# A change to a kernel

A Trainium2 kernel in raw Bass. Each change is traced through the code before it is run; then its result is given, and at the end why.

## The inputs

From the reference program:

~~~python
kernel_name = 'mk_adj_resnorm_d2_adj_r2_de5e19'
_drawn_inputs = setup_inputs
def setup_inputs(seed: int=0):
    np.random.seed(seed)
    _w = jnp.asarray
    def _rec_inputs():
        import jax
        import jax.numpy as jnp
        _gk = jax.random.key(seed)
        x = -9.806e-05 + 1 * jax.random.normal(jax.random.fold_in(_gk, 1), (2048, 64), jnp.float32)
        _a = jax.random.bernoulli(jax.random.fold_in(_gk, 2), 0.000976562, (2048, 2048))
        _af = _a.astype(jnp.float32)
        adj = _af
        return (x, adj)
    x, adj = _rec_inputs()
    def _L0_gnn_setup():
        import jax, jax.numpy as jnp
        import numpy as np
        N, D_IN, D_OUT = (4096, 64, 64)
        MAX_NEIGH = 100
        DECAY = 0.5
        key = jax.random.key(seed)
        k1, k2, k3, k4 = jax.random.split(key, 4)
        stdv = 1.0 / np.sqrt(D_OUT)
        inputs = {'input': jax.random.normal(k1, (N, D_IN), dtype=jnp.float32), 'adj': jax.random.randint(k2, (N, N), 0, 2).astype(jnp.float32), 'weight': jax.random.uniform(k3, (D_IN, D_OUT), minval=-stdv, maxval=stdv, dtype=jnp.float32), 'bias': jax.random.uniform(k4, (D_OUT,), minval=-stdv, maxval=stdv, dtype=jnp.float32)}
        return inputs
    _L0_gnn_all = _L0_gnn_setup()
    _L0_gnn_in = {k: v for k, v in _L0_gnn_all.items() if k in ('weight', 'bias')}
    del _L0_gnn_all
    def _L1_gnn_setup():
        import jax, jax.numpy as jnp
        import numpy as np
        N, D_IN, D_OUT = (8192, 64, 64)
        AVG_DEG = 32.0
        L2_EPS = 1e-12
        key = jax.random.key(seed)
        kx, ka, kw, kb = jax.random.split(key, 4)
        X = jax.random.normal(kx, (N, D_IN), dtype=jnp.float32)
        adj = (jax.random.uniform(ka, (N, N)) < AVG_DEG / N).astype(jnp.float32)
        bound = 1.0 / np.sqrt(2 * D_IN)
        W = jax.random.uniform(kw, (2 * D_IN, D_OUT), dtype=jnp.float32, minval=-bound, maxval=bound)
        b = jax.random.uniform(kb, (D_OUT,), dtype=jnp.float32, minval=-bound, maxval=bound)
        return {'X': X, 'adj': adj, 'W': W, 'b': b}
    _L1_gnn_all = _L1_gnn_setup()
    _L1_gnn_in = {k: v for k, v in _L1_gnn_all.items() if k in ('W', 'b')}
    del _L1_gnn_all
    return {'x': x, 'adj': adj, 'L0_gnn_weight': _L0_gnn_in['weight'], 'L0_gnn_bias': _L0_gnn_in['bias'], 'L1_gnn_W': _L1_gnn_in['W'], 'L1_gnn_b': _L1_gnn_in['b']}
def setup_inputs(seed=0):
    import zlib
    import numpy as np
    out = dict(_drawn_inputs(seed))
    spreads = {}
    factors = {'L1_gnn_b': 3.942}
    for name, (base, spread) in spreads.items():
        noise = np.random.default_rng([zlib.crc32(name.encode()), seed]).standard_normal(out[name].shape)
        drawn = base * np.exp(spread * noise) if base else spread * noise
        out[name] = jnp.asarray(drawn.astype(out[name].dtype))
    for name, factor in factors.items():
        out[name] = (out[name] * factor).astype(out[name].dtype)
    return out
~~~

## The kernel

This version passes the check below. Parts that the changes do not touch are left out, as marked.

~~~python
from contextlib import ExitStack
import concourse.bass as bass
from concourse import mybir
P = 128
N, D = 2048, 64
NB = N // P
PARTS = 3
PD = PARTS * D
CH = 512
RT = CH // P
PAIRS = N // (2 * CH)
QB = 4
UNITS = 2 * NB // QB
RING = 8
WRING = 4
LAG = 3
PT = 2 * RT
SECOND = NB
FINISH = SECOND + LAG + 1
TS = 256
NEIGH = 100
EXP1 = 128
LN_EPS = 1e-5
SS_MIN = 1e-24
GENERAL_STEPS = (12, 20)
SUP_SCALE = 2.0 ** (127 - NEIGH)
LAYER1 = [(0, 0), (0, 1), (1, 0), (0, 2), (0, 3), (1, 1), (0, 4), (1, 2), (0, 5), (1, 3), (1, 4), (1, 5)]
LAST = 1
ALU = mybir.AluOpType
ACT = mybir.ActivationFunctionType
AX_X = mybir.AxisListType.X
F32 = mybir.dt.float32
BF16 = mybir.dt.bfloat16
I16 = mybir.dt.int16
I32 = mybir.dt.int32
def build(nc, x, adj, w0, b0, w1, b1, out):
    with ExitStack() as ctx:
        def sb(name, shape, dt):
            return ctx.enter_context(nc.sbuf_tensor(name, shape, dt))
        def psum(name, shape, dt):
            return ctx.enter_context(nc.psum_tensor(name, shape, dt))
        def sem(name):
            return ctx.enter_context(nc.semaphore(name))
# ... lines 44 to 46 left out
        xs = sb("xs", [P, NB, D], F32)
        xb = sb("xb", [P, NB, D], F32)
        xT = sb("xT", [P, NB // 2, P], F32)
        sup32 = sb("sup32", [P, NB, D], F32)
        left32 = sb("left32", [P, NB, D], F32)
        sup = sb("sup", [P, NB, PD], BF16)
        x1 = sb("x1", [P, NB, D], F32)
        x1T = sb("x1T", [P, PT // 2, P], F32)
        yu = sb("yu", [P, NB, 2, D], F32)
        ysp = sb("ysp", [P, NB, PD + 2], BF16)
# ... lines 57 to 60 left out
        wd0 = sb("wd0", [P, 2, D], F32)
        wd1 = sb("wd1", [P, 2, 2, D], F32)
        b0row = sb("b0row", [P, D], F32)
        b1row = sb("b1row", [P, D], F32)
        t0 = sb("t0", [P, 2 * PT, D], F32)
# ... lines 66 to 68 left out
        root = sb("root", [P, 2, 2 * PT], F32)
        small = sb("small", [P, 4, 2 * PT], F32)
        outs = sb("outs", [P, NB, D], F32)
# ... lines 72 to 75 left out
        weighted = sb("weighted", [P, 1], I32)
        def over_stage(k):
            return stage[:, k, :, :].rearrange("p r n -> p (r n)")
# ... lines 79 to 84 left out
        tmp = psum("tmp", [P, 2, CH], F32)
# ... lines 86 to 88 left out
        x_loaded = [sem(f"x_loaded{h}") for h in range(2)]
        w0_loaded = sem("w0_loaded")
        par_loaded = sem("par_loaded")
        adj_loaded = [sem(f"adj_loaded{i}") for i in range(RING)]
        wd_zeroed = sem("wd_zeroed")
        zeroed = sem("zeroed")
        ident32_ready = sem("ident32_ready")
        consts = sem("consts")
        xT_done = sem("xT_done")
        xT_ready = sem("xT_ready")
        sup_done = sem("sup_done")
        sup_steps = sem("sup_steps")
        sup_left = sem("sup_left")
        biased = sem("biased")
        scaled = sem("scaled")
        added = sem("added")
        squared = sem("squared")
        normed = sem("normed")
        summed = sem("summed")
        centred = sem("centred")
        spreads = sem("spreads")
        sup_ready = sem("sup_ready")
        tmp_full = sem("tmp_full")
        tmp_read = sem("tmp_read")
        cnt_done = [sem(f"cnt_done{i}") for i in range(2)]
        w_ready = [sem(f"w_ready{i}") for i in range(2)]
        w_used = [sem(f"w_used{i}") for i in range(2)]
        acc_read = sem("acc_read")
        x1_ready = sem("x1_ready")
        y_ready = sem("y_ready")
# ... lines 119 to 140 left out
        stored = sem("stored")
        groups = [(p, NB // 2 - 1 - k, c) for p in range(PAIRS) for k in range(NB // 2) for c in range(2)]
        fills = []
        for i, g in enumerate(groups):
            if i == FINISH + 5:
                fills += [("x1T", 0)]
            if i == FINISH + 6:
                fills += [("yu", 0, 0), ("yu", 0, 1)]
            fills.append(("adj", g))
        fills += [("x1T", 1), ("yu", 1, 0), ("yu", 1, 1)]
        fills += [("odd",)]
        number = {f: i for i, f in enumerate(fills)}
        def unit(p, bp, c):
            return p * UNITS + (NB // QB - 1 - bp // 2) * 2 + c
        def nth(p, b):
            return p * NB + NB - 1 - b
        x_v = x.rearrange("(t p) d -> p t d", p=P)
        out_v = out.rearrange("(t p) d -> p t d", p=P)
        adj_v = adj.rearrange("(c r p) (q n) -> c q p r n", r=RT, p=P, n=QB * P)
        block = ctx.enter_context(nc.Block())
        @block.sync
        def _(sp):
            for h in (1, 0):
                sp.dma_start(xs[:, h * PT:(h + 1) * PT, :], x_v[:, h * PT:(h + 1) * PT, :]).then_inc(x_loaded[h], 16)
            for p in range(PAIRS):
                for q in range(NB // QB):
                    for c in range(2):
                        u = p * UNITS + 2 * q + c
                        if u >= RING:
                            v = u - RING
                            old = (v // UNITS, 2 * (NB // QB - 1 - v % UNITS // 2), v % 2)
                            sp.wait_ge(tmp_full, number[("adj", old)] + 1)
                            sp.wait_ge(looked, groups.index(old) + 1)
                        sp.dma_start(stage[:, u % RING, :, :],
                                     adj_v[2 * p + c, NB // QB - 1 - q]).then_inc(adj_loaded[u % RING], 16)
            for g in range(2):
                sp.wait_ge(out_ready, g + 1)
                sp.dma_start(out_v[:, g * PT:(g + 1) * PT, :],
                             outs[:, g * PT:(g + 1) * PT, :]).then_inc(stored, 16)
            sp.wait_ge(stored, 32)
            sp.wait_ge(weighted_ready, 1)
            with sp.If(sp.value_load(weighted[0:1, 0:1]) > 0):
                sp.wait_ge(g_start, 1)
                for layer in range(2):
                    with sp.Fori(0, NB) as t:
                        n = t + layer * NB
                        sp.wait_ge(g_done, n + 1)
                        sp.dma_start(g_adj, adj[bass.ds(t * P, P), :]).then_inc(g_loaded, 16)
                        if layer == 1:
                            sp.wait_ge(g_done, n + 2)
                            sp.dma_start(out[bass.ds(t * P, P), :], outs[:, 0, :]).then_inc(g_stored, 16)
                sp.wait_ge(g_stored, 16 * (NB + 1))
        @block.gpsimd
        def _(pool):
            nc.gpsimd.memset(ident32[:], 0.0).then_inc(zeroed, 1)
            nc.gpsimd.memset(ident16[:], 0.0).then_inc(zeroed, 1)
            nc.gpsimd.memset(suffix[:], -float(EXP1)).then_inc(zeroed, 1)
            nc.gpsimd.memset(rest[:], -float(EXP1)).then_inc(zeroed, 1)
            def select(t, op, fill, s=1):
                return nc.gpsimd.affine_select(out=t[:, :], in_=t[:, :], compare_op=op, fill=fill, base=0,
                                               pattern=[[-s, P]], channel_multiplier=s)
            pool.wait_ge(zeroed, 4)
            select(ident32, ALU.not_equal, 1.0).then_inc(ident32_ready, 1)
            select(ident16, ALU.not_equal, 1.0).then_inc(consts, 1)
            pool.wait_ge(consts, 1)
            select(suffix, ALU.is_ge, 0.0).then_inc(consts, 1)
            select(rest, ALU.is_ge, 0.0, -1).then_inc(consts, 1)
            pool.wait_ge(consts, 3)
            select(suffix, ALU.not_equal, float(EXP1 * NEIGH)).then_inc(consts, 1)
            select(rest, ALU.not_equal, -float(EXP1 * (NEIGH + 1))).then_inc(consts, 1)
            nc.gpsimd.memset(ysp[:, :, PD:PD + 2], 1.0).then_inc(consts, 1)
            for p in range(PAIRS):
                for c in range(2):
                    pool.wait_ge(cnt_done[c], (p + 1) * NB)
                for b in range(p * PT, (p + 1) * PT):
                    d = adjT[:, b, b * P:(b + 1) * P]
                    nc.gpsimd.tensor_tensor(d, d, ident16[:, :], ALU.add).then_inc(diag_ready, 1)
                pool.wait_ge(tmp_read, number[("yu", p, 1)] + 1)
                u = yu[:, p * PT:(p + 1) * PT, 1, :]
                nc.gpsimd.tensor_tensor(u, u, b1row[:, :].unsqueeze(1).to_broadcast([P, PT, D]),
                                        ALU.add).then_inc(biased, 1)
            pool.wait_ge(biased, PAIRS)
            for g, step in LAYER1:
                v = slice(PT * g, PT * g + PT)
                if step == 0:
                    pool.wait_ge(scaled, g + 1)
                    nc.gpsimd.tensor_tensor(t0[:, v, :], t0[:, v, :], yu[:, v, 1, :], ALU.add).then_inc(added, 1)
                if step == 2 and g < LAST:
                    pool.wait_ge(normed, g + 1)
                    nc.gpsimd.tensor_tensor(t0[:, v, :], t0[:, v, :], x1[:, v, :], ALU.add).then_inc(summed, 1)
        @block.scalar
        def _(act):
            act.wait_ge(wd_zeroed, 2)
            for h in range(2):
                act.dma_start(wd0[h * D:(h + 1) * D, h, :], w0).then_inc(w0_loaded, 16)
            act.dma_start(b0row[:, :], b0.partition_broadcast(P)).then_inc(par_loaded, 16)
            act.dma_start(b1row[:, :], b1.partition_broadcast(P)).then_inc(par_loaded, 16)
            for h in range(2):
                act.dma_start(wd1[h * D:(h + 1) * D, h, 0, :], w1[D:2 * D, :]).then_inc(par_loaded, 16)
                act.dma_start(wd1[h * D:(h + 1) * D, h, 1, :], w1[0:D, :]).then_inc(par_loaded, 16)
            for k, h in enumerate((1, 0)):
                act.wait_ge(xT_done, k + 1)
                nc.scalar.copy(xT[:, 4 * h:4 * h + 4, :],
                               acc[:, 2 * h:2 * h + 2, :].rearrange("p a (b n) -> p (a b) n", n=P)).then_inc(xT_ready, 1)
            for k, h in enumerate((1, 0)):
                v = slice(h * PT, (h + 1) * PT)
                act.wait_ge(sup_done, k + 1)
                nc.scalar.activation(sup32[:, v, :], acc[:, 4 + 2 * h:6 + 2 * h, :].rearrange("p a (b d) -> p (a b) d", d=D),
                                     ACT.Copy, scale=SUP_SCALE).then_inc(sup_steps, 1)
                act.wait_ge(sup_steps, 3 * k + 1)
                nc.scalar.copy(sup[:, v, 0:D], sup32[:, v, :]).then_inc(sup_steps, 1)
                act.wait_ge(sup_left, k + 1)
                nc.scalar.copy(sup[:, v, D:2 * D], left32[:, v, :]).then_inc(sup_steps, 1)
            def take_root(n, k, v):
                act.wait_ge(to_root, n + 1)
                nc.scalar.activation(root[:, k, v], var[:, k, v], ACT.Sqrt).then_inc(rooted, 1)
            for p in range(PAIRS):
                for b in reversed(range(NB)):
                    for c in range(2):
                        n = nth(p, b)
                        act.wait_ge(cnt_done[c], n + 1)
                        if n >= WRING:
                            act.wait_ge(w_used[c], n - WRING + 1)
                        nc.scalar.activation(wts[:, c, b % WRING, :].bitcast(I16), cnt[:, c, :],
                                             ACT.Relu).then_inc(w_ready[c], 1)
                    if p == 1 and b == NB - 3 - LAG:
                        take_root(0, 0, slice(0, PT))
            take_root(1, 0, slice(0, PT))
            n = 2
            for g, step in LAYER1:
                v = slice(PT * g, PT * g + PT)
                if step == 0:
                    act.wait_ge(added, g + 1)
                    nc.scalar.activation(t1[:, v, :], t0[:, v, :], ACT.Relu).then_inc(squared, 1)
                    act.wait_ge(squared, 2 * g + 1)
                    nc.scalar.activation(t2[:, v, :], t1[:, v, :], ACT.Square).then_inc(squared, 1)
                if step == 1 or step == 4:
                    take_root(n, 1 if step == 1 else 0, v)
                    n += 1
                if step == 3:
                    act.wait_ge(centred, g + 1)
                    nc.scalar.activation(t1[:, v, :], t2[:, v, :], ACT.Square).then_inc(spreads, 1)
            act.wait_ge(weighted_ready, 1)
            with act.If(act.value_load(weighted[0:1, 0:1]) > 0):
                with act.Fori(0, 3 * NB) as n:
                    act.wait_ge(g_to_root, n + 1)
                    nc.scalar.activation(root[:, 0, 0:1], var[:, 0, 0:1], ACT.Sqrt).then_inc(g_rooted, 1)
        @block.vector
        def _(dve):
            steps = [0]
            def link(ins):
                steps[0] += 1
                ins.then_inc(chain, 1)
                dve.wait_ge(chain, steps[0])
            roots = [0]
            def tmp_bank(f):
                n = number[f]
                dve.wait_ge(tmp_full, n + 1)
                return tmp[:, n % 2, :]
            def spread(v):
                return v.unsqueeze(2).to_broadcast([P, v.shape[1], D])
            def inverse_root(k, v):
                roots[0] += 1
                dve.wait_ge(rooted, roots[0])
                y, h = small[:, 2, v], small[:, 3, v]
                link(nc.vector.reciprocal(y, root[:, k, v]))
                link(nc.vector.tensor_tensor(h, y, y, ALU.mult))
                link(nc.vector.scalar_tensor_tensor(out=h, in0=h, scalar=-0.5, in1=var[:, k, v],
                                                    op0=ALU.mult, op1=ALU.mult))
                link(nc.vector.scalar_tensor_tensor(out=h, in0=h, scalar=1.5, in1=y, op0=ALU.add, op1=ALU.mult))
                return spread(h)
            def center(v):
                link(nc.vector.reduce_sum(small[:, 0, v], t0[:, v, :], AX_X))
                link(nc.vector.scalar_tensor_tensor(out=t2[:, v, :], in0=spread(small[:, 0, v]), scalar=-1.0 / D,
                                                    in1=t0[:, v, :], op0=ALU.mult, op1=ALU.add))
            def variance(k, v):
                link(nc.vector.tensor_tensor(t1[:, v, :], t2[:, v, :], t2[:, v, :], ALU.mult))
                link(nc.vector.reduce_sum(small[:, 1, v], t1[:, v, :], AX_X))
                nc.vector.tensor_scalar(var[:, k, v], small[:, 1, v], 1.0 / D, LN_EPS,
                                        ALU.mult, ALU.add).then_inc(to_root, 1)
            def finish_layer0(p, step):
                v, w = slice(0, PT), slice(p * PT, (p + 1) * PT)
                if step == 0:
                    for c in range(2):
                        dve.wait_ge(w_used[c], (p + 1) * NB)
                        sums = acc[:, c * RT:(c + 1) * RT, 0:PD].rearrange("p t (k d) -> p t d k", k=PARTS)
                        nc.vector.reduce_sum(t0[:, c * RT:(c + 1) * RT, :], sums, AX_X).then_inc(acc_read, 1)
                if step == 1:
                    dve.wait_ge(acc_read, 2 * p + 2)
                    link(nc.vector.tensor_tensor(t0[:, v, :], t0[:, v, :], xb[:, w, :], ALU.add))
                    center(v)
                if step == 2:
                    variance(0, v)
                if step == 4:
                    r = inverse_root(0, v)
                    nc.vector.tensor_tensor(x1[:, w, :], t2[:, v, :], r, ALU.mult).then_inc(x1_ready, 1)
                if step == 5:
                    bank = tmp_bank(("x1T", p))
                    nc.vector.tensor_copy(x1T[:, :, :], bank.rearrange("p (k n) -> p k n", k=4)).then_inc(tmp_read, 1)
                if step == 6:
                    for h in range(2):
                        bank = tmp_bank(("yu", p, h))
                        t = p * PT + h * RT
                        nc.vector.tensor_copy(yu[:, t:t + RT, :, :],
                                              bank.rearrange("p (t s d) -> p t s d", t=RT, s=2)).then_inc(tmp_read, 1)
                    dve.wait_ge(tmp_read, number[("yu", p, 1)] + 1)
                if step == 7:
                    link(nc.vector.tensor_copy(ysp[:, w, 0:D], yu[:, w, 0, :]))
                    link(nc.vector.tensor_tensor(t0[:, v, :], yu[:, w, 0, :], ysp[:, w, 0:D], ALU.subtract))
                    link(nc.vector.tensor_copy(ysp[:, w, D:2 * D], t0[:, v, :]))
                    nc.vector.tensor_tensor(ysp[:, w, 2 * D:3 * D], t0[:, v, :], ysp[:, w, D:2 * D],
                                            ALU.subtract).then_inc(y_ready, 1)
            def look(i):
                if i > 0:
                    dve.wait_ge(looked, i)
                p, bp, c = groups[i]
                a = stage[:, unit(p, bp, c) % RING, 2 * (1 - bp % 2):2 * (1 - bp % 2) + 2, :]
                nc.vector.scalar_tensor_tensor(out=verdict[:, :].rearrange("p (r n) -> p r n", r=2), in0=a, scalar=1.0,
                                               in1=a, op0=ALU.is_equal, op1=ALU.not_equal,
                                               accum_out=odd[:, i:i + 1]).then_inc(looked, 1)
            nc.vector.memset(wd0[:], 0.0).then_inc(wd_zeroed, 1)
            nc.vector.memset(wd1[:], 0.0).then_inc(wd_zeroed, 1)
            for i, g in enumerate(groups):
                p, bp, c = g
                if i in (1, 3):
                    k = i // 2
                    v = slice((1 - k) * PT, (2 - k) * PT)
                    dve.wait_ge(sup_steps, 3 * k + 2)
                    nc.vector.tensor_tensor(left32[:, v, :], sup32[:, v, :], sup[:, v, 0:D],
                                            ALU.subtract).then_inc(sup_left, 1)
                    dve.wait_ge(sup_steps, 3 * k + 3)
                    nc.vector.tensor_tensor(sup[:, v, 2 * D:3 * D], left32[:, v, :], sup[:, v, D:2 * D],
                                            ALU.subtract).then_inc(sup_ready, 1)
                if i == 6:
                    dve.wait_ge(par_loaded, 16 * 6)
                    dve.wait_ge(x_loaded[0], 16)
                    dve.wait_ge(x_loaded[1], 16)
                    link(nc.vector.tensor_tensor(xb[:, :, :], xs[:, :, :],
                                                 b0row[:, :].unsqueeze(1).to_broadcast([P, NB, D]), ALU.add))
                if i >= FINISH:
                    finish_layer0(0, i - FINISH)
                bank = tmp_bank(("adj", g))
                i0 = (2 * p + c) * CH
                nc.vector.tensor_scalar(adjT[:, 2 * bp:2 * bp + 2, i0:i0 + CH],
                                        bank.bitcast(BF16).rearrange("p (k n) -> p k n", k=2), 0.0, None,
                                        ALU.not_equal).then_inc(tmp_read, 1)
                look(i)
            nc.vector.memset(ones[:, :], 1.0).then_inc(odd_ready, 1)
            dve.wait_ge(looked, len(groups))
            nc.vector.reduce_sum(odd_sum[:, :], odd[:, :], AX_X).then_inc(odd_ready, 1)
            for step in range(8):
                finish_layer0(1, step)
            bank = tmp_bank(("odd",))
            nc.vector.tensor_copy(weighted[0:1, :], bank[0:1, 0:1]).then_inc(tmp_read, 1)
            dve.wait_ge(tmp_read, len(fills))
            nc.vector.sem_inc(weighted_ready, 1)
            def layer1(g, step):
                v = slice(PT * g, PT * g + PT)
                a, b, c = t0[:, v, :], t1[:, v, :], t2[:, v, :]
                if step == 0:
                    for q in (2 * g, 2 * g + 1):
                        u = slice(RT * q, RT * q + RT)
                        dve.wait_ge(agg_done, q + 1)
                        nc.vector.tensor_scalar(small[:, 2, u], agg[q][:, :, PD], 1.0, None,
                                                ALU.max).then_inc(chain, 1)
                        nc.vector.reduce_sum(t0[:, u, :], agg[q][:, :, 0:PD].rearrange("p t (k d) -> p t d k", k=PARTS),
                                             AX_X).then_inc(chain, 1)
                    steps[0] += 4
                    dve.wait_ge(chain, steps[0])
                    link(nc.vector.reciprocal(small[:, 3, v], small[:, 2, v]))
                    nc.vector.tensor_tensor(a, a, spread(small[:, 3, v]), ALU.mult).then_inc(scaled, 1)
                if step == 1:
                    dve.wait_ge(squared, 2 * g + 2)
                    link(nc.vector.reduce_sum(small[:, 0, v], c, AX_X))
                    nc.vector.tensor_scalar(var[:, 1, v], small[:, 0, v], SS_MIN, None, ALU.max).then_inc(to_root, 1)
                if step == 2:
                    r = inverse_root(1, v)
                    nc.vector.tensor_tensor(a, b, r, ALU.mult).then_inc(normed, 1)
                if step == 3:
                    if g == LAST:
                        dve.wait_ge(normed, g + 1)
                        link(nc.vector.tensor_tensor(a, a, x1[:, v, :], ALU.add))
                    else:
                        dve.wait_ge(summed, g + 1)
                    link(nc.vector.reduce_sum(small[:, 0, v], a, AX_X))
                    nc.vector.scalar_tensor_tensor(out=c, in0=spread(small[:, 0, v]), scalar=-1.0 / D, in1=a,
                                                   op0=ALU.mult, op1=ALU.add).then_inc(centred, 1)
                if step == 4:
                    dve.wait_ge(spreads, g + 1)
                    link(nc.vector.reduce_sum(small[:, 1, v], b, AX_X))
                    nc.vector.tensor_scalar(var[:, 0, v], small[:, 1, v], 1.0 / D, LN_EPS,
                                            ALU.mult, ALU.add).then_inc(to_root, 1)
                if step == 5:
                    dve.wait_ge(centred, g + 1)
                    r = inverse_root(0, v)
                    nc.vector.tensor_tensor(outs[:, v, :], c, r, ALU.mult).then_inc(out_ready, 1)
            for g, step in LAYER1:
                layer1(g, step)
            def general(layer, t):
                n, k = t + layer * NB, [0]
                base = 1 + layer * GENERAL_STEPS[0] * NB
                def glink(ins):
                    k[0] += 1
                    ins.then_inc(g_chain, 1)
                    dve.wait_ge(g_chain, t * GENERAL_STEPS[layer] + (base + k[0]))
                def groot(m):
                    dve.wait_ge(g_rooted, m + 1)
                    y, h = small[:, 2, 0:1], small[:, 3, 0:1]
                    glink(nc.vector.reciprocal(y, root[:, 0, 0:1]))
                    glink(nc.vector.tensor_tensor(h, y, y, ALU.mult))
                    glink(nc.vector.scalar_tensor_tensor(out=h, in0=h, scalar=-0.5, in1=var[:, 0, 0:1],
                                                         op0=ALU.mult, op1=ALU.mult))
                    glink(nc.vector.scalar_tensor_tensor(out=h, in0=h, scalar=1.5, in1=y, op0=ALU.add, op1=ALU.mult))
                    return h
                def gnorm(m, dst, done):
                    glink(nc.vector.reduce_sum(small[:, 0, 0:1], a, AX_X))
                    glink(nc.vector.scalar_tensor_tensor(out=c, in0=small[:, 0, 0:1].to_broadcast([P, D]),
                                                         scalar=-1.0 / D, in1=a, op0=ALU.mult, op1=ALU.add))
                    glink(nc.vector.tensor_tensor(b, c, c, ALU.mult))
                    glink(nc.vector.reduce_sum(small[:, 1, 0:1], b, AX_X))
                    nc.vector.tensor_scalar(var[:, 0, 0:1], small[:, 1, 0:1], 1.0 / D, LN_EPS,
                                            ALU.mult, ALU.add).then_inc(g_to_root, 1)
                    r = groot(m)
                    if layer == 1:
                        dve.wait_ge(g_stored, t * 16 + 16)
                    nc.vector.tensor_scalar(dst, c, r, None, ALU.mult).then_inc(done, 1)
                a, b, c = t0[:, 0, :], t1[:, 0, :], t2[:, 0, :]
                dve.wait_ge(g_loaded, n * 16 + 16)
                if layer == 0:
                    glink(nc.vector.tensor_scalar(g_keep, g_adj, 0.0, 0.5, ALU.is_equal, ALU.max))
                    glink(nc.vector.tensor_tensor_scan(g_decay[:, ::-1], g_keep[:, ::-1], g_least, 1.0,
                                                       ALU.mult, ALU.max))
                    nc.vector.tensor_tensor(g_wts, g_decay1, g_decay, ALU.subtract).then_inc(g_operand, 1)
                else:
                    nc.vector.tensor_copy(g_wts, g_adj).then_inc(g_operand, 1)
# ... lines 476 to 483 left out
                else:
# ... lines 485 to 493 left out
                    glink(nc.vector.reduce_sum(small[:, 0, 0:1], b, AX_X))
                    nc.vector.tensor_scalar(var[:, 0, 0:1], small[:, 0, 0:1], SS_MIN, None, ALU.max).then_inc(g_to_root, 1)
                    r = groot(t * 2 + NB)
                    glink(nc.vector.scalar_tensor_tensor(out=a, in0=a, scalar=r,
                                                         in1=x1[:, bass.ds(t, 1), :].rearrange("p t d -> p (t d)"),
                                                         op0=ALU.mult, op1=ALU.add))
                    gnorm(t * 2 + NB + 1, outs[:, 0, :], g_done)
                assert k[0] == GENERAL_STEPS[layer], k[0]
            dve.wait_ge(weighted_ready, 1)
            with dve.If(dve.value_load(weighted[0:1, 0:1]) > 0):
                dve.wait_ge(stored, 32)
                nc.vector.sem_inc(g_stored, 16)
                nc.vector.memset(g_least, 2.0 ** -NEIGH).then_inc(g_done, 1)
                nc.vector.tensor_scalar(g_sup[:, :, :], sup32[:, :, :], 2.0 / SUP_SCALE, None, ALU.mult).then_inc(g_chain, 1)
                nc.vector.memset(g_ends, 1.0).then_inc(g_start, 1)
                dve.wait_ge(g_start, 1)
                dve.wait_ge(g_done, 1)
# ... lines 511 to 513 left out
                dve.wait_ge(g_x1, 1)
                nc.vector.tensor_copy(xT[:, :, :], acc[:, 0:RT, :].rearrange("p a (b n) -> p (a b) n", n=P)).then_inc(g_x1, 1)
                dve.wait_ge(g_x1, 3)
                yv = acc[:, :, :].rearrange("p k (t s d) -> p (k t) s d", t=2, s=2)
                nc.vector.tensor_copy(g_y[:, :, 0:D], yv[:, :, 0, :]).then_inc(g_y_done, 1)
                nc.vector.memset(g_y[:, :, D:D + 2], 1.0).then_inc(g_y_done, 1)
                nc.vector.tensor_tensor(yu[:, :, 1, :], yv[:, :, 1, :],
                                        b1row[:, :].unsqueeze(1).to_broadcast([P, NB, D]), ALU.add).then_inc(g_y_done, 1)
                dve.wait_ge(g_y_done, 3)
                with dve.Fori(0, NB) as t:
                    general(1, t)
        @block.tensor
        def _(pe):
            def tmp_bank(f):
                n = number[f]
                if n >= 2:
                    pe.wait_ge(tmp_read, n - 1)
                return tmp[:, n % 2, :]
            def transpose_adj(i):
                p, bp, c = groups[i]
                u = unit(p, bp, c)
                pe.wait_ge(adj_loaded[u % RING], 16 * (u // RING + 1))
                bank = tmp_bank(("adj", groups[i])).bitcast(BF16)
                halves = stage[:, u % RING, :, :].bitcast(BF16)
                for k in range(2):
                    for r in range(RT):
                        j0 = ((2 * bp + k) % QB) * P
                        last = nc.tensor.transpose(bank[:, k * CH + r * P:k * CH + (r + 1) * P],
                                                   halves[:, r, 2 * j0 + 1:2 * (j0 + P):2], ident16[:, :])
                last.then_inc(tmp_full, 1)
            def count(p, b, c):
                n = nth(p, b)
                i0 = (2 * p + c) * CH
                if n >= 1:
                    pe.wait_ge(w_ready[c], n)
                pe.wait_ge(tmp_read, number[("adj", (p, b // 2, c))] + 1)
                if b < NB - 1:
                    nc.tensor.matmul(cnt[:, c, :], rest[:, :], adjT[:, b + 1, i0:i0 + CH], start=False, stop=False,
                                     skip_group_check=True)
                nc.tensor.matmul(cnt[:, c, :], suffix[:, :], adjT[:, b, i0:i0 + CH], start=(b == NB - 1), stop=True,
                                 skip_group_check=True).then_inc(cnt_done[c], 1)
            def weigh(p, b, c):
                n = nth(p, b)
                pe.wait_ge(w_ready[c], n + 1)
                if p == 0 and b in (NB - 1, PT - 1):
                    pe.wait_ge(sup_ready, 1 if b >= PT else 2)
                if b == NB - 1 and p > 0:
                    pe.wait_ge(acc_read, 2 * (p - 1) + c + 1)
                for r in range(RT):
                    last = nc.tensor.matmul(acc[:, c * RT + r, 0:PD], wts[:, c, b % WRING, r * P:(r + 1) * P],
                                            sup[:, b, :], start=(b == NB - 1 and r % 2 == 0), stop=(b == 0),
                                            skip_group_check=True)
                last.then_inc(w_used[c], 1)
            def transpose_x1(p):
                pe.wait_ge(x1_ready, p + 1)
                bank = tmp_bank(("x1T", p))
                for k in range(4):
                    t = p * PT + 2 * k
                    last = nc.tensor.transpose(bank[:, k * P:(k + 1) * P],
                                               x1[:, t:t + 2, :].rearrange("p t d -> p (t d)"), ident32[:, :])
                last.then_inc(tmp_full, 1)
            def multiply_x1(p):
                pe.wait_ge(par_loaded, 16 * 6)
                pe.wait_ge(tmp_read, number[("x1T", p)] + 1)
                for h in range(2):
                    bank = tmp_bank(("yu", p, h))
                    for k in range(2):
                        last = nc.tensor.matmul(bank[:, k * TS:(k + 1) * TS], x1T[:, 2 * h + k, :],
                                                wd1[:, :, :, :].rearrange("p t s d -> p (t s d)"),
                                                start=True, stop=True)
                    last.then_inc(tmp_full, 1)
            def general(layer, t):
                n = t + layer * NB
# ... lines 587 to 597 left out
            def aggregate(g, half):
                for r in range(RT):
                    t = g * RT + r
                    for b in range(half * PT, half * PT + PT):
                        last = nc.tensor.matmul(agg[g][:, r, 0:PD + 1], adjT[:, b, t * P:(t + 1) * P],
                                                ysp[:, b, 0:PD + 1], start=(b == 0 and r % 2 == 0),
                                                stop=(b == NB - 1), skip_group_check=True)
                if half == 1:
                    last.then_inc(agg_done, 1)
            pe.wait_ge(ident32_ready, 1)
            for n, h in enumerate((1, 0)):
                pe.wait_ge(x_loaded[h], 16)
                for k in range(4):
                    t = h * PT + 2 * k
# ... lines 612 to 638 left out
            for n in range(len(blocks) - LAG, len(blocks)):
                weigh(*blocks[n], 0)
                weigh(*blocks[n], 1)
            pe.wait_ge(y_ready, 1)
            pe.wait_ge(diag_ready, PT)
            aggregate(0, 0)
            pe.wait_ge(acc_read, 2 * PAIRS)
            aggregate(1, 0)
            aggregate(2, 0)
            transpose_x1(1)
            multiply_x1(1)
            pe.wait_ge(odd_ready, 2)
            nc.tensor.matmul(tmp_bank(("odd",))[0:1, 0:1], odd_sum[:, :], ones[:, :], start=True,
                             stop=True).then_inc(tmp_full, 1)
            pe.wait_ge(tmp_read, len(fills))
            aggregate(3, 0)
            pe.wait_ge(y_ready, 2)
            pe.wait_ge(diag_ready, NB)
            for g in range(NB // RT):
                aggregate(g, 1)
            pe.wait_ge(weighted_ready, 1)
# ... lines 660 to 676 left out
_INS = ['x', 'adj', 'L0_gnn_weight', 'L0_gnn_bias', 'L1_gnn_W', 'L1_gnn_b']
_OUTS = [((N, D), 'float32')]
def kernel(**inputs):
# ... lines 680 to 685 left out
    for name in _INS:
        a = _np.ascontiguousarray(inputs[name])
        arrays[f"in_{name}_dram"] = a
        args.append(nc.dram_tensor(f"in_{name}_dram", a.shape, _mybir.dt.from_np(a.dtype), kind="ExternalInput").ap())
    for i, (shape, dtype) in enumerate(_OUTS):
        dt = _mybir.dt.from_np(_np.dtype(dtype))
        args.append(nc.dram_tensor(f"out_{i}_dram", shape, dt, kind="ExternalOutput").ap())
# ... lines 693 to 696 left out
~~~

## The check

Each version is built for the chip and then run in the instruction-level simulator with its race detector on. The run must end, and the outputs must be finite and agree with the reference within bounds. A version can fail by a data race, a semaphore race, a deadlock, NaN or inf, wrong values, a read of memory that it has not written, or a refusal by the build. The simulator fills memory that was never written with NaN and refuses most reads of bytes that still belong to an earlier tile.

## Change 1, to the kernel above

~~~diff
--- before.py
+++ after.py
@@ -24,8 +24,13 @@
 SS_MIN = 1e-24
 GENERAL_STEPS = (12, 20)
 SUP_SCALE = 2.0 ** (127 - NEIGH)
-LAYER1 = [(0, 0), (0, 1), (1, 0), (0, 2), (0, 3), (1, 1), (0, 4), (1, 2), (0, 5), (1, 3), (1, 4), (1, 5)]
-LAST = 1
+BATCHES = [(0, 2), (2, 3), (3, 4)]
+LAYER1 = [(0, 0), (0, 1), (1, 0), (0, 2), (0, 3), (1, 1), (2, 0), (0, 4), (1, 2), (2, 1), (0, 5), (1, 3), (2, 2),
+          (1, 4), (2, 3), (1, 5), (2, 4), (2, 5)]
+LAST = len(BATCHES) - 1
+LOOKS = {i: [] for i in range(2 * NB)}
+for k in range(2 * NB):
+    LOOKS[min(max(k, 4 + k // 2 if k < 8 else k), 2 * NB - 1)].append(k)
 ALU = mybir.AluOpType
 ACT = mybir.ActivationFunctionType
 AX_X = mybir.AxisListType.X
@@ -99,6 +104,11 @@
         sup_done = sem("sup_done")
         sup_steps = sem("sup_steps")
         sup_left = sem("sup_left")
+        xb_ready = sem("xb_ready")
+        act_warm = sem("act_warm")
+        resid = sem("resid")
+        y_cast = sem("y_cast")
+        y_left = sem("y_left")
         biased = sem("biased")
         scaled = sem("scaled")
         added = sem("added")
@@ -109,7 +119,7 @@
         spreads = sem("spreads")
         sup_ready = sem("sup_ready")
         tmp_full = sem("tmp_full")
-        tmp_read = sem("tmp_read")
+        tmp_read = {e: sem(f"tmp_read_{e}") for e in ("dve", "act")}
         cnt_done = [sem(f"cnt_done{i}") for i in range(2)]
         w_ready = [sem(f"w_ready{i}") for i in range(2)]
         w_used = [sem(f"w_used{i}") for i in range(2)]
@@ -150,6 +160,9 @@
         fills += [("x1T", 1), ("yu", 1, 0), ("yu", 1, 1)]
         fills += [("odd",)]
         number = {f: i for i, f in enumerate(fills)}
+        reader = ["act" if f in (("x1T", 0), ("yu", 0, 0), ("yu", 0, 1), ("yu", 1, 1)) else "dve" for f in fills]
+        def wait_read(eng, n):
+            eng.wait_ge(tmp_read[reader[n]], reader[:n + 1].count(reader[n]))
         def unit(p, bp, c):
             return p * UNITS + (NB // QB - 1 - bp // 2) * 2 + c
         def nth(p, b):
@@ -173,11 +186,11 @@
                             sp.wait_ge(looked, groups.index(old) + 1)
                         sp.dma_start(stage[:, u % RING, :, :],
                                      adj_v[2 * p + c, NB // QB - 1 - q]).then_inc(adj_loaded[u % RING], 16)
-            for g in range(2):
+            for g, (first, end) in enumerate(BATCHES):
+                v = slice(RT * first, RT * end)
                 sp.wait_ge(out_ready, g + 1)
-                sp.dma_start(out_v[:, g * PT:(g + 1) * PT, :],
-                             outs[:, g * PT:(g + 1) * PT, :]).then_inc(stored, 16)
-            sp.wait_ge(stored, 32)
+                sp.dma_start(out_v[:, v, :], outs[:, v, :]).then_inc(stored, 16)
+            sp.wait_ge(stored, 16 * len(BATCHES))
             sp.wait_ge(weighted_ready, 1)
             with sp.If(sp.value_load(weighted[0:1, 0:1]) > 0):
                 sp.wait_ge(g_start, 1)
@@ -209,19 +222,36 @@
             select(suffix, ALU.not_equal, float(EXP1 * NEIGH)).then_inc(consts, 1)
             select(rest, ALU.not_equal, -float(EXP1 * (NEIGH + 1))).then_inc(consts, 1)
             nc.gpsimd.memset(ysp[:, :, PD:PD + 2], 1.0).then_inc(consts, 1)
+            pool.wait_ge(par_loaded, 16 * 6)
+            for h in range(2):
+                pool.wait_ge(x_loaded[h], 16)
+            nc.gpsimd.tensor_tensor(xb[:, :, :], xs[:, :, :], b0row[:, :].unsqueeze(1).to_broadcast([P, NB, D]),
+                                    ALU.add).then_inc(xb_ready, 1)
             for p in range(PAIRS):
+                if p == 0:
+                    pool.wait_ge(xb_ready, 1)
+                    pool.wait_ge(acc_read, 2)
+                    nc.gpsimd.tensor_tensor(t0[:, 0:PT, :], t0[:, 0:PT, :], xb[:, 0:PT, :], ALU.add).then_inc(resid, 1)
                 for c in range(2):
                     pool.wait_ge(cnt_done[c], (p + 1) * NB)
                 for b in range(p * PT, (p + 1) * PT):
                     d = adjT[:, b, b * P:(b + 1) * P]
                     nc.gpsimd.tensor_tensor(d, d, ident16[:, :], ALU.add).then_inc(diag_ready, 1)
-                pool.wait_ge(tmp_read, number[("yu", p, 1)] + 1)
+                for h in range(2):
+                    wait_read(pool, number[("yu", p, h)])
                 u = yu[:, p * PT:(p + 1) * PT, 1, :]
                 nc.gpsimd.tensor_tensor(u, u, b1row[:, :].unsqueeze(1).to_broadcast([P, PT, D]),
                                         ALU.add).then_inc(biased, 1)
+                if p == 0:
+                    w, y = slice(0, PT), yu[:, 0:PT, 0, :]
+                    pool.wait_ge(y_cast, 1)
+                    nc.gpsimd.tensor_tensor(left32[:, w, :], y, ysp[:, w, 0:D], ALU.subtract).then_inc(y_left, 1)
+                    pool.wait_ge(y_cast, 2)
+                    nc.gpsimd.tensor_tensor(ysp[:, w, 2 * D:3 * D], left32[:, w, :], ysp[:, w, D:2 * D],
+                                            ALU.subtract).then_inc(y_ready, 1)
             pool.wait_ge(biased, PAIRS)
             for g, step in LAYER1:
-                v = slice(PT * g, PT * g + PT)
+                v = slice(RT * BATCHES[g][0], RT * BATCHES[g][1])
                 if step == 0:
                     pool.wait_ge(scaled, g + 1)
                     nc.gpsimd.tensor_tensor(t0[:, v, :], t0[:, v, :], yu[:, v, 1, :], ALU.add).then_inc(added, 1)
@@ -231,6 +261,7 @@
         @block.scalar
         def _(act):
             act.wait_ge(wd_zeroed, 2)
+            nc.scalar.activation(root[:, 1, 0:1], wd0[:, 0, 0:1], ACT.Sqrt).then_inc(act_warm, 1)
             for h in range(2):
                 act.dma_start(wd0[h * D:(h + 1) * D, h, :], w0).then_inc(w0_loaded, 16)
             act.dma_start(b0row[:, :], b0.partition_broadcast(P)).then_inc(par_loaded, 16)
@@ -254,6 +285,14 @@
             def take_root(n, k, v):
                 act.wait_ge(to_root, n + 1)
                 nc.scalar.activation(root[:, k, v], var[:, k, v], ACT.Sqrt).then_inc(rooted, 1)
+            def act_bank(f):
+                return tmp[:, number[f] % 2, :]
+            def take_products(p, h):
+                t = p * PT + h * RT
+                act.wait_ge(tmp_full, number[("yu", p, h)] + 1)
+                nc.scalar.copy(yu[:, t:t + RT, :, :],
+                               act_bank(("yu", p, h)).rearrange("p (t s d) -> p t s d", t=RT, s=2))\
+                    .then_inc(tmp_read["act"], 1)
             for p in range(PAIRS):
                 for b in reversed(range(NB)):
                     for c in range(2):
@@ -265,10 +304,24 @@
                                              ACT.Relu).then_inc(w_ready[c], 1)
                     if p == 1 and b == NB - 3 - LAG:
                         take_root(0, 0, slice(0, PT))
+                    if p == 1 and b == NB - 1 - FINISH + SECOND - 5:
+                        act.wait_ge(tmp_full, number[("x1T", 0)] + 1)
+                        nc.scalar.copy(x1T[:, :, :], act_bank(("x1T", 0)).rearrange("p (k n) -> p k n", k=4))\
+                            .then_inc(tmp_read["act"], 1)
+                    if p == 1 and b == NB - 1 - FINISH + SECOND - 6:
+                        take_products(0, 0)
+                        take_products(0, 1)
+                        for h in range(2):
+                            wait_read(act, number[("yu", 0, h)])
+                        nc.scalar.copy(ysp[:, 0:PT, 0:D], yu[:, 0:PT, 0, :]).then_inc(y_cast, 1)
+                    if p == 1 and b == NB - 1 - FINISH + SECOND - 8:
+                        act.wait_ge(y_left, 1)
+                        nc.scalar.copy(ysp[:, 0:PT, D:2 * D], left32[:, 0:PT, :]).then_inc(y_cast, 1)
             take_root(1, 0, slice(0, PT))
+            take_products(1, 1)
             n = 2
             for g, step in LAYER1:
-                v = slice(PT * g, PT * g + PT)
+                v = slice(RT * BATCHES[g][0], RT * BATCHES[g][1])
                 if step == 0:
                     act.wait_ge(added, g + 1)
                     nc.scalar.activation(t1[:, v, :], t0[:, v, :], ACT.Relu).then_inc(squared, 1)
@@ -327,24 +380,27 @@
                         nc.vector.reduce_sum(t0[:, c * RT:(c + 1) * RT, :], sums, AX_X).then_inc(acc_read, 1)
                 if step == 1:
                     dve.wait_ge(acc_read, 2 * p + 2)
-                    link(nc.vector.tensor_tensor(t0[:, v, :], t0[:, v, :], xb[:, w, :], ALU.add))
+                    if p == 0:
+                        dve.wait_ge(resid, 1)
+                    else:
+                        link(nc.vector.tensor_tensor(t0[:, v, :], t0[:, v, :], xb[:, w, :], ALU.add))
                     center(v)
                 if step == 2:
                     variance(0, v)
                 if step == 4:
                     r = inverse_root(0, v)
                     nc.vector.tensor_tensor(x1[:, w, :], t2[:, v, :], r, ALU.mult).then_inc(x1_ready, 1)
-                if step == 5:
+                if step == 5 and p == 1:
                     bank = tmp_bank(("x1T", p))
-                    nc.vector.tensor_copy(x1T[:, :, :], bank.rearrange("p (k n) -> p k n", k=4)).then_inc(tmp_read, 1)
-                if step == 6:
+                    nc.vector.tensor_copy(x1T[:, :, :], bank.rearrange("p (k n) -> p k n", k=4)).then_inc(tmp_read["dve"], 1)
+                if step == 6 and p == 1:
+                    bank = tmp_bank(("yu", p, 0))
+                    t = p * PT
+                    nc.vector.tensor_copy(yu[:, t:t + RT, :, :],
+                                          bank.rearrange("p (t s d) -> p t s d", t=RT, s=2)).then_inc(tmp_read["dve"], 1)
                     for h in range(2):
-                        bank = tmp_bank(("yu", p, h))
-                        t = p * PT + h * RT
-                        nc.vector.tensor_copy(yu[:, t:t + RT, :, :],
-                                              bank.rearrange("p (t s d) -> p t s d", t=RT, s=2)).then_inc(tmp_read, 1)
-                    dve.wait_ge(tmp_read, number[("yu", p, 1)] + 1)
-                if step == 7:
+                        wait_read(dve, number[("yu", p, h)])
+                if step == 7 and p == 1:
                     link(nc.vector.tensor_copy(ysp[:, w, 0:D], yu[:, w, 0, :]))
                     link(nc.vector.tensor_tensor(t0[:, v, :], yu[:, w, 0, :], ysp[:, w, 0:D], ALU.subtract))
                     link(nc.vector.tensor_copy(ysp[:, w, D:2 * D], t0[:, v, :]))
@@ -371,41 +427,36 @@
                     dve.wait_ge(sup_steps, 3 * k + 3)
                     nc.vector.tensor_tensor(sup[:, v, 2 * D:3 * D], left32[:, v, :], sup[:, v, D:2 * D],
                                             ALU.subtract).then_inc(sup_ready, 1)
-                if i == 6:
-                    dve.wait_ge(par_loaded, 16 * 6)
-                    dve.wait_ge(x_loaded[0], 16)
-                    dve.wait_ge(x_loaded[1], 16)
-                    link(nc.vector.tensor_tensor(xb[:, :, :], xs[:, :, :],
-                                                 b0row[:, :].unsqueeze(1).to_broadcast([P, NB, D]), ALU.add))
                 if i >= FINISH:
                     finish_layer0(0, i - FINISH)
                 bank = tmp_bank(("adj", g))
                 i0 = (2 * p + c) * CH
                 nc.vector.tensor_scalar(adjT[:, 2 * bp:2 * bp + 2, i0:i0 + CH],
                                         bank.bitcast(BF16).rearrange("p (k n) -> p k n", k=2), 0.0, None,
-                                        ALU.not_equal).then_inc(tmp_read, 1)
-                look(i)
+                                        ALU.not_equal).then_inc(tmp_read["dve"], 1)
+                for k in LOOKS[i]:
+                    look(k)
             nc.vector.memset(ones[:, :], 1.0).then_inc(odd_ready, 1)
             dve.wait_ge(looked, len(groups))
             nc.vector.reduce_sum(odd_sum[:, :], odd[:, :], AX_X).then_inc(odd_ready, 1)
             for step in range(8):
                 finish_layer0(1, step)
             bank = tmp_bank(("odd",))
-            nc.vector.tensor_copy(weighted[0:1, :], bank[0:1, 0:1]).then_inc(tmp_read, 1)
-            dve.wait_ge(tmp_read, len(fills))
+            nc.vector.tensor_copy(weighted[0:1, :], bank[0:1, 0:1]).then_inc(tmp_read["dve"], 1)
+            wait_read(dve, len(fills) - 1)
             nc.vector.sem_inc(weighted_ready, 1)
             def layer1(g, step):
-                v = slice(PT * g, PT * g + PT)
+                v = slice(RT * BATCHES[g][0], RT * BATCHES[g][1])
                 a, b, c = t0[:, v, :], t1[:, v, :], t2[:, v, :]
                 if step == 0:
-                    for q in (2 * g, 2 * g + 1):
+                    for q in range(*BATCHES[g]):
                         u = slice(RT * q, RT * q + RT)
                         dve.wait_ge(agg_done, q + 1)
                         nc.vector.tensor_scalar(small[:, 2, u], agg[q][:, :, PD], 1.0, None,
                                                 ALU.max).then_inc(chain, 1)
                         nc.vector.reduce_sum(t0[:, u, :], agg[q][:, :, 0:PD].rearrange("p t (k d) -> p t d k", k=PARTS),
                                              AX_X).then_inc(chain, 1)
-                    steps[0] += 4
+                        steps[0] += 2
                     dve.wait_ge(chain, steps[0])
                     link(nc.vector.reciprocal(small[:, 3, v], small[:, 2, v]))
                     nc.vector.tensor_tensor(a, a, spread(small[:, 3, v]), ALU.mult).then_inc(scaled, 1)
@@ -501,7 +552,7 @@
                 assert k[0] == GENERAL_STEPS[layer], k[0]
             dve.wait_ge(weighted_ready, 1)
             with dve.If(dve.value_load(weighted[0:1, 0:1]) > 0):
-                dve.wait_ge(stored, 32)
+                dve.wait_ge(stored, 16 * len(BATCHES))
                 nc.vector.sem_inc(g_stored, 16)
                 nc.vector.memset(g_least, 2.0 ** -NEIGH).then_inc(g_done, 1)
                 nc.vector.tensor_scalar(g_sup[:, :, :], sup32[:, :, :], 2.0 / SUP_SCALE, None, ALU.mult).then_inc(g_chain, 1)
@@ -527,7 +578,7 @@
             def tmp_bank(f):
                 n = number[f]
                 if n >= 2:
-                    pe.wait_ge(tmp_read, n - 1)
+                    wait_read(pe, n - 2)
                 return tmp[:, n % 2, :]
             def transpose_adj(i):
                 p, bp, c = groups[i]
@@ -546,7 +597,7 @@
                 i0 = (2 * p + c) * CH
                 if n >= 1:
                     pe.wait_ge(w_ready[c], n)
-                pe.wait_ge(tmp_read, number[("adj", (p, b // 2, c))] + 1)
+                wait_read(pe, number[("adj", (p, b // 2, c))])
                 if b < NB - 1:
                     nc.tensor.matmul(cnt[:, c, :], rest[:, :], adjT[:, b + 1, i0:i0 + CH], start=False, stop=False,
                                      skip_group_check=True)
@@ -574,7 +625,7 @@
                 last.then_inc(tmp_full, 1)
             def multiply_x1(p):
                 pe.wait_ge(par_loaded, 16 * 6)
-                pe.wait_ge(tmp_read, number[("x1T", p)] + 1)
+                wait_read(pe, number[("x1T", p)])
                 for h in range(2):
                     bank = tmp_bank(("yu", p, h))
                     for k in range(2):
@@ -650,7 +701,8 @@
             pe.wait_ge(odd_ready, 2)
             nc.tensor.matmul(tmp_bank(("odd",))[0:1, 0:1], odd_sum[:, :], ones[:, :], start=True,
                              stop=True).then_inc(tmp_full, 1)
-            pe.wait_ge(tmp_read, len(fills))
+            for n in (len(fills) - 2, len(fills) - 1):
+                wait_read(pe, n)
             aggregate(3, 0)
             pe.wait_ge(y_ready, 2)
             pe.wait_ge(diag_ready, NB)
~~~

### Trace

1. The hunks, in order.
- Constants: `BATCHES`, an 18-entry `LAYER1`, `LAST = 2`, and `LOOKS`, which delays early looks.
- Semaphores: `xb_ready`, `act_warm`, `resid`, `y_cast`, `y_left` are new; `tmp_read` splits into "dve" and "act".
- `reader` and `wait_read`: each fill of the two `tmp` banks gets a reading engine.
- sync: three output stores, `stored` up to 48.
- gpsimd: takes over `xb`, the residual add into `t0` for p=0, and the split of `ysp` for p=0 through `left32`.
- scalar: a warming Sqrt into `root[:, 1, 0:1]`; copies of `x1T`, `yu` and `ysp` placed inside the weights loop.
- vector: loses those steps for p=0; `layer1` goes by batch.
- tensor: `tmp_bank`, `count`, `multiply_x1` and the tail wait through `wait_read`.

2. Constants first. NB=16, PT=8, LAG=3, SECOND=16, so FINISH = 16+3+1 = 20. `groups` has 2·8·2 = 32 entries. Group i is (p, 7−k, c), with i = 16p + 2k + c.

3. Looks. `min(max(k, 4 + k // 2 if k < 8 else k), 31)` puts looks 0,1 at i=4; 2,3 at 5; 4,5 at 6; 6,7 at 7; 8 at 8; 31 at 31. The order stays rising, so `dve.wait_ge(looked, i)` is met by earlier looks. Does the delay starve the ring? Unit 8 replaces v=0, whose last group is (0,6,0), index 2, and sync waits for `looked` at 3. Look 2 is issued at i=5, which needs only units already in the 8-slot ring. That closes.

4. Fill numbers. `x1T` 0 is inserted before group 25 and the two `yu` 0 fills before group 26. So groups 0 to 24 are fills 0 to 24, `("x1T",0)` is 25, group 25 is 26, `("yu",0,0)` is 27, `("yu",0,1)` is 28, group 26 is 29, group 27 is 30. Readers: 25, 27 and 28 are "act"; the others up to 30 are "dve". Banks go by n % 2: fills 27 and 29 share bank 1, fills 28 and 30 share bank 0.

5. The reuse wait. TensorE's `tmp_bank` runs `wait_read(pe, n - 2)`. For fill 29 that is fill 27: `tmp_read["act"]` must reach `reader[:28].count("act")` = 2. For fill 30 it is fill 28: "act" must reach 3. Is one engine's counter sufficient? The previous user of the same bank is exactly n−2, so the right read is named.

6. Where the scalar engine makes those reads. They stand inside `for b in reversed(range(NB))`, after the inner `for c in range(2)` loop.
- `b == NB - 1 - FINISH + SECOND - 5`: 15−20+16−5 = 6, copy of `x1T`.
- `... - 6`: b = 5, `take_products(0, 0)` and `take_products(0, 1)`.
- `... - 8`: b = 3, second cast into `ysp`.
With `nth(1, b)` = 31−b, these are blocks 25, 26 and 28.

7. Can the scalar engine get to block 26's tail? First trip: block 0 has `cnt_done[c]` at 1 and nothing in between. Middle trip, b=9, n=22: `cnt_done` at 23, then `take_root(0, ...)`. Block 25, b=6: `cnt_done[c]` at 26 needs count(1,6,c), which reads groups with bp=3, indices 24 and 25, fills 24 and 26. Neither needs an act read: fill 26 waits for fill 24, a "dve" read. So these fills alone do not prevent the `x1T` copy. Whether TensorE issues `multiply_x1(0)` before count 25 is decided in lines 612 to 638, left out; nothing is concluded from that.

8. Block 26, b=5. Before the products the scalar queue meets `act.wait_ge(cnt_done[c], n + 1)`, that is `cnt_done[0]` at 27. Only `count` c=0 raises it among the printed lines of the main path, once per block, so the 27th increment is count(1, 5, 0).
That call runs `wait_read(pe, number[("adj", (p, b // 2, c))])` before its matmuls. Here b//2 = 2, the group is (1, 2, 0), k=5, index 16+10+0 = 26, fill 29. The wait is on `tmp_read["dve"]` at `reader[:30].count("dve")` = 30−3 = 27.

9. Who gives the 27th "dve" increment? VectorE's group loop increments once per group; groups 0 to 25 give 26, and `finish_layer0(0, 5)` and `(0, 6)` no longer read a bank because of `and p == 1`. The 27th is group 26's `tensor_scalar`, after `dve.wait_ge(tmp_full, 30)`. The `tmp_full` increment for fill 29 comes from `transpose_adj(26)`, whose `tmp_bank` waits for `tmp_read["act"]` at 2 by step 5.

10. Who gives the second "act" increment? The first is the `x1T` copy at block 25. The second is `take_products(0, 0)`, placed after both c passes of block 26. So the ring is: scalar waits for `cnt_done[0]` 27; count 26 waits for group 26 to be read by VectorE; VectorE waits for `transpose_adj(26)`; that waits for the scalar read of fill 27; and that read sits behind the scalar wait in program order. ScalarE's queue is strict FIFO by the Trainium skill's TensorE page, and a wait stops its instruction stream, so the products cannot overtake.

11. Could the left-out TensorE loop break the ring? A different interleaving of `transpose_adj`, `count` and `multiply_x1` does not alter the waits inside those printed functions: fill 29 is never written until fill 27 is read. Even an early `multiply_x1(0)` only fills bank 1; it does not read it. The ring is independent of issue order.

12. The former version had VectorE read both `yu` banks at i=26 before its own group 26, with no dependence on a count of block 26. Moving the reads to the scalar queue behind block 26 creates the dependence.

13. Remaining places, briefly. `y_ready` has two incrementing engines: gpsimd for p=0, VectorE for p=1. VectorE's increment needs `yu` 1, from `multiply_x1(1)`, which TensorE issues after `pe.wait_ge(y_ready, 1)`; ordered. gpsimd's residual add waits for `acc_read` 2 and VectorE waits for `resid`; ordered. gpsimd's new operands are all in SBUF, so its lack of PSUM access is respected. `left32` for blocks 0 to 7 is rewritten long after its scalar cast into `sup`. `steps[0] += 2` per quarter matches two `chain` increments per q. Store batches cover 0–8, 8–12, 12–16. None of these fails earlier.

14. Weighing. The one fault is certain on every schedule: no output store can start, since `out_ready` comes after layer 1. No printed line points to an earlier race, NaN or build refusal. The forecast is a stall at block 26 of the weights loop, with ScalarE, TensorE and VectorE waiting on one another.

Verdict before the run: it deadlocks (chance of passing: 3 in 100).

### Result

The version failed with a data race.

~~~text
RaceCondition: Single-core race (core 0)
WRITE(wd0) without proper synchronization with prior op READ(wd0) which is Activation instruction #1, but this WRITE is only synchronized with Activation instructions through #0. The current op is SDMA packets on HWDGE queue of Activation (qActDynamicHW) engines 0,1,2,3,4,5,6,7,8,9,10,11,12,13,14,15 (#0 on engine 0).
Prior Instruction I-218 : ACT Activation wait:S[wd_zeroed]>=2 out=[dt.float32@root_set+16:[[32, 128], [1, 1]]] in=[dt.float32@wd0_set:[[128, 128], [1, 1]], 0, 1, 0] func=ActivationFunctionType.Sqrt  update:S[act_warm]++1
Current Instruction I-219 : ACT DMACopy out=[dt.float32@wd0_set:[[128, 64], [1, 64]]] in=[dt.float32@in_L0_gnn_weight_dram_set:[[64, 64], [1, 64]]] queue=qActDynamicHW mode=Copy oob_is_err=True cce_op=AluOpType.bypass single_packet=False ant_dge_precooked=False  update:S[w0_loaded]+=16
~~~

## Trying a fix

The message names I-218, the new Sqrt that reads `wd0[:, 0, 0:1]` on all 128 partitions, and I-219, the first `w0` DMA, which writes partitions 0 to 63. The wait `wd_zeroed` at 2 orders both after the memsets, but nothing orders the DMA after the Sqrt's read; `act_warm` is raised and never awaited. A wait for it at 1 before the DMA loop covers both halves. No other new read by a printed line has this slip. The race ended the run before the ring of steps 8 to 10 could show, and those steps hold: `take_products(0, 0)` must run before block 26's first `cnt_done` wait. Its condition therefore moves from b = 5 to b = 6, behind the `x1T` copy, which `multiply_x1(0)` needs.

~~~diff
--- before.py
+++ after.py
@@ -263,4 +263,5 @@
             act.wait_ge(wd_zeroed, 2)
             nc.scalar.activation(root[:, 1, 0:1], wd0[:, 0, 0:1], ACT.Sqrt).then_inc(act_warm, 1)
+            act.wait_ge(act_warm, 1)
             for h in range(2):
                 act.dma_start(wd0[h * D:(h + 1) * D, h, :], w0).then_inc(w0_loaded, 16)
@@ -309,5 +310,5 @@
                         nc.scalar.copy(x1T[:, :, :], act_bank(("x1T", 0)).rearrange("p (k n) -> p k n", k=4))\
                             .then_inc(tmp_read["act"], 1)
-                    if p == 1 and b == NB - 1 - FINISH + SECOND - 6:
+                    if p == 1 and b == NB - 1 - FINISH + SECOND - 5:
                         take_products(0, 0)
                         take_products(0, 1)
~~~

The Sqrt completes before either `wd0` DMA is issued. After block 25 both `w_ready` counts are 26, enough for everything TensorE can issue before count 26. Fills 27 and 28 must precede fill 29, which count 26 needs, so the earlier products close no new ring. The risk is another race among the moved `left32`, `ysp` and `tmp` accesses, or a left-out line that still relies on an old placement; a pass is more likely than not. Chance of passing: 77 in 100.

The patched version deadlocked.

~~~text
DeadlockException: Deadlock detected!
simulate(): machine quiescent with 17 timeline(s) still parked — deadlock:
  core 0 I-1770: parked on SemWait { wait: SyncWait { sync_type: semaphore, id: 137, ant_name: Some("tmp_read_act"), wait_mode: sem_ge_imm, wait_value: Some(1), wait_reg: None }, receive_overhead_ns: 12 }
  core 0 I-185: parked on SemWait { wait: SyncWait { sync_type: semaphore, id: 137, ant_name: Some("tmp_read_act"), wait_mode: sem_ge_imm, wait_value: Some(2), wait_reg: None }, receive_overhead_ns: 8 }
  core 0 I-386: parked on SemWait { wait: SyncWait { sync_type: semaphore, id: 139, ant_name: Some("cnt_done1"), wait_mode: sem_ge_imm, wait_value: Some(25), wait_reg: None }, receive_overhead_ns: 4 }
[cut]
~~~

### A second try, on top of the first

The `wd0` race is gone; the ring's repair fell short, since it left the `x1T` copy too late. I-1770, likely TensorE in `multiply_x1(0)`, needs `tmp_read_act` at 1: fill 25 read. I-185 asks for 2, likely gpsimd before its `yu` add. I-386 asks for `cnt_done1` at 25, ScalarE's c = 1 pass of block 24. The list is cut. So TensorE meets `multiply_x1(0)` before count(1, 7, 1), while the copy stood behind block 25. When ScalarE parks at that c = 1 wait, TensorE is already at `multiply_x1(0)`, so a copy just ahead of the wait adds no need. Both `yu` reads go there too, the first because a left-out `transpose_adj(26)` may also precede that count. The first cast follows them; the second stays at b = 3.

~~~diff
--- before.py
+++ after.py
@@ -299,4 +299,13 @@
                     for c in range(2):
                         n = nth(p, b)
+                        if p == 1 and c == 1 and b == NB - 1 - FINISH + SECOND - 4:
+                            act.wait_ge(tmp_full, number[("x1T", 0)] + 1)
+                            nc.scalar.copy(x1T[:, :, :], act_bank(("x1T", 0)).rearrange("p (k n) -> p k n", k=4))\
+                                .then_inc(tmp_read["act"], 1)
+                            take_products(0, 0)
+                            take_products(0, 1)
+                            for h in range(2):
+                                wait_read(act, number[("yu", 0, h)])
+                            nc.scalar.copy(ysp[:, 0:PT, 0:D], yu[:, 0:PT, 0, :]).then_inc(y_cast, 1)
                         act.wait_ge(cnt_done[c], n + 1)
                         if n >= WRING:
@@ -306,14 +315,4 @@
                     if p == 1 and b == NB - 3 - LAG:
                         take_root(0, 0, slice(0, PT))
-                    if p == 1 and b == NB - 1 - FINISH + SECOND - 5:
-                        act.wait_ge(tmp_full, number[("x1T", 0)] + 1)
-                        nc.scalar.copy(x1T[:, :, :], act_bank(("x1T", 0)).rearrange("p (k n) -> p k n", k=4))\
-                            .then_inc(tmp_read["act"], 1)
-                    if p == 1 and b == NB - 1 - FINISH + SECOND - 5:
-                        take_products(0, 0)
-                        take_products(0, 1)
-                        for h in range(2):
-                            wait_read(act, number[("yu", 0, h)])
-                        nc.scalar.copy(ysp[:, 0:PT, 0:D], yu[:, 0:PT, 0, :]).then_inc(y_cast, 1)
                     if p == 1 and b == NB - 1 - FINISH + SECOND - 8:
                         act.wait_ge(y_left, 1)
~~~

Fill 25 is then read before `cnt_done1` 25 is awaited, fill 27 can follow it, and fill 28 needs only VectorE's read of fill 26. The products end before any later count is required, so both known rings open. The counts on `tmp_read["act"]` and `y_cast` stay the same. What remains is a race not yet reached, in the gpsimd split of `ysp` or in the tail, or a dependence in the left-out TensorE loop. Chance of passing: 80 in 100.

The patched version passed the check.

The run confirms the two repairs together, in the simulator and not on a chip. The patch cures both faults. It delays the `wd0` DMAs until the Sqrt completes, and makes ScalarE's block 24, c = 1 weights wait for both products. Placing the reads just before that wait, rather than behind block 23, rests on the parked state and on a guess about the left-out TensorE loop. The first try's "close no new ring" speaks only of the moved products: the `x1T` copy, which that try left behind block 25, already closed the ring at block 24.

## Why change 1 failed

The deciding rule is in the message, which counts the DMA as synchronised only through Activation #0. The Trainium skill's PSUM page agrees: a sequencer waits for earlier instructions to be dispatched, not completed. The earlier kernel issued these DMAs straight after `act.wait_ge(wd_zeroed, 2)`, with no reader before them.

The second fault follows another rule: a read that frees a bank must not stand behind a wait that needs an operation which the bank's writer issues after its own wait for that read. Before the change VectorE made these reads, outside the scalar queue's waits on `cnt_done`.

The unordered pair alone would likely not change the output on a chip, though the deadlock would keep the failing version from finishing: the read cannot spoil the weights, and `take_root` overwrites the Sqrt result before `inverse_root(1, v)` reads it (not run).

The trace in hindsight. Step 1 listed "a warming Sqrt into `root[:, 1, 0:1]`" and named neither its input nor the DMA after it; no later step visited the place. Step 14 then claimed "No printed line points to an earlier race", and its "The one fault" is wrong as well, since the race and the ring at block 24 are there too. A search for waits on `act_warm` in the printed lines of the failing version finds none.

The ring of steps 8 to 11 holds up on recount, but the forecast of a stall at block 26 does not: with the race gone and the products moved to block 25, the run stopped ScalarE at block 24, c = 1. The first try left the `x1T` copy where the change had put it, so the failing version would meet that earlier ring too. Step 7 rightly left open whether `multiply_x1(0)` comes before count 25, but step 14 then named block 26 all the same.

Step 7 is wrong in one place: `take_root(0, ...)` comes at `NB - 3 - LAG` = 10, after block n=21 with `cnt_done` at 22, not at b=9, n=22 and 23. Neither ring depends on it.

To carry over. When a compute instruction is inserted before a DMA on the same queue, compare the bytes it reads or writes with those of the DMA, and where they conflict look for a wait on its completion semaphore or an explicit drain: program order alone does not order the pair. When a bank's read moves to another engine's queue, check every wait in front of it against what the bank's writer issues after its own first wait for that read.
